# A change to a kernel

A Trainium2 kernel in raw Bass. Each change is traced through the code before it is run; then its result is given, and at the end why.

## The inputs

The reference program's inputs, by name, type and shape:

~~~text
L0_attn_a_x: float32 [8, 512, 256]
L0_attn_a_Wq: float32 [256, 1024]
L0_attn_a_Wk: float32 [256, 2048]
L0_attn_a_Wv: float32 [256, 2048]
L0_attn_a_Wb: float32 [256, 16]
L0_attn_a_Wa: float32 [256, 8]
L0_attn_a_A_log: float32 [8]
L0_attn_a_dt_bias: float32 [8]
L0_attn_a_conv_q_w: float32 [1024, 1, 4]
L0_attn_a_conv_k_w: float32 [2048, 1, 4]
L0_attn_a_conv_v_w: float32 [2048, 1, 4]
L0_attn_a_Wg: float32 [256, 1024]
L0_attn_a_norm_w: float32 [128]
L0_attn_a_Wo: float32 [1024, 256]
L0_attn_b_Wq: float32 [256, 2048]
L0_attn_b_Wk: float32 [256, 512]
L0_attn_b_Wv: float32 [256, 512]
L0_attn_b_Wg: float32 [2048, 4]
L0_attn_b_Wd: float32 [512, 4]
L0_attn_b_Wo: float32 [2048, 256]
L0_ffn_W1: float32 [512, 256]
L0_ffn_b1: float32 [512]
L0_ffn_W2: float32 [512, 512]
L0_ffn_b2: float32 [512]
L0_ffn_W3: float32 [256, 512]
L0_ffn_b3: float32 [256]
~~~

## The kernel

This version passes the check below. Parts that the changes do not touch are left out, as marked.

~~~python
from contextlib import ExitStack
import numpy as np
import concourse.bass as bass
from concourse import mybir
ACT = mybir.ActivationFunctionType
ALU = mybir.AluOpType
F32 = mybir.dt.float32
F32R = mybir.dt.float32r
AX_X = mybir.AxisListType.X
P = 128
B, L, D = 8, 512, 256
KD = D // P
TT = L // P
H = 8
NJ = 2
C = 64
NC = L // C
CONV = 4
NAB = H * NJ + H
LN_EPS = 1e-5
NORM_GUARD = 1e-24
TINY = 1.17549435e-38
NEG = -1.0e30
HKV, G = 4, 4
UNREACHED = 1.0e28
LEVELS = (4, 5, 6)
SM = 1 << LEVELS[0]
# ... lines 28 to 53 left out
    lev = np.zeros((P, len(LEVELS), C), np.float32)
# ... lines 55 to 72 left out
        self.eng, self.sem, self.n, self.base = eng, sem, 0, 0
    def link(self, ins):
        self.n += 1
        ins.then_inc(self.sem, 1)
        self.eng.wait_ge(self.sem, self.base + self.n)
# ... lines 78 to 83 left out
def build_tables(nc, io, sems):
    BH = B * H
    with ExitStack() as ctx:
        def sb(name, shape, dtype=F32):
            return ctx.enter_context(nc.sbuf_tensor(name, shape, dtype))
# ... lines 89 to 131 left out
        def _(sp):
# ... lines 133 to 158 left out
            sp.dma_start(io["gd_d"], gd[:].rearrange("p k n -> p (k n)")).then_inc(s["t_out0"], 16)
            sp.wait_ge(s["t_glo"], 1)
            sp.dma_start(tab[C:P, :, 4, :], g_lo[:]).then_inc(s["t_move"], 16)
            sp.wait_ge(s["t_move"], 16)
# ... lines 163 to 169 stand in the diff
        def _(pool):
            nc.gpsimd.memset(eps[:], LN_EPS).then_inc(s["t_init"], 1)
            nc.gpsimd.memset(tab[:], 0.0).then_inc(s["t_init"], 1)
            for i, name in enumerate(("t_out0", "t_out1", "t_tr", "t_sig", "t_xlo")):
# ... lines 174 to 184 left out
                            mm = nc.tensor.transpose(ps_x[:, k, m * P:(m + 1) * P], xn[:, m, k * P:(k + 1) * P], cc["ident"])
# ... lines 186 to 240 left out
        def _(dve):
# ... lines 242 to 246 left out
            with dve.Fori(0, B // 2) as pair:
                for par in (0, 1):
# ... lines 249 to 260 left out
                    for m in range(TT):
                        ins = V.tensor_scalar(xn[:, m, :], x[par][:, m, :], mv[:, m, 0:1], rstd[:, m:m + 1], ALU.subtract, ALU.mult)
# ... lines 263 to 296 left out
K0, K1, V0, V1, QB, GB = range(6)
NB = 6
def delta_rule(nc, io, sems):
    with ExitStack() as ctx:
        def sb(name, shape, dtype=F32):
            return ctx.enter_context(nc.sbuf_tensor(name, shape, dtype))
# ... lines 303 to 306 left out
        HC = NC // 2
        QN = 4
        const = sb("g_const", [P, NCONST])
        cc = {k: const[:, lo:hi] for k, (lo, hi) in CONSTS.items()}
        levels = cc["levels"].rearrange("p (l n) -> p l n", l=len(LEVELS))
        norm_w = sb("g_norm_w", [P, 1])
# ... lines 313 to 315 left out
        taps = some(2, "g_taps", [P, 5, CONV])
        tab = some(2, "g_tab", [P, 5, NC])
        ctab = some(QN, "g_ctab", [P, 2, NC])
        conv = some(2, "g_conv", [P, L])
        kT = some(QN, "g_kT", [P, L, NJ])
        vT = sb("g_vT", [P, L, NJ])
        qT = sb("g_qT", [P, L])
# ... lines 323 to 338 stand in the diff
        rep = sb("g_rep", [P, 3, P], F32R)
        gsum = sb("g_gsum", [P, 2, NC, C], F32R)
        at = some(QN, "g_at", [P, NC, P])
        qg = some(2, "g_qg", [P, NC, P])
        gate = some(QN, "g_gate", [P, L])
        S = some(2, "g_S", [P, P])
        R = sb("g_R", [P, P])
        us = sb("g_us", [P, P])
        osq = sb("g_osq", [P, TT, P])
        oss, oden, osd, orec = (sb(f"g_{n}", [P, TT]) for n in ("oss", "oden", "osd", "orec"))
        on = sb("g_on", [P, TT, P])
        oT = sb("g_oT", [P, L])
# ... lines 351 to 354 left out
        tiny = sb("g_tiny", [P, 1])
        lev = ps("g_lev", [P, 2, HC, P])
        r = [ps(f"g_r{i}", [P, L]) for i in range(4)]
        chn = ps("g_chn", [P, TT, P])
# ... lines 359 to 366 stand in the diff
        def by_chunk(bank, n=P):
            return bank[:].rearrange("p (c n) -> p c n", n=n)
        def half(m, hf):
            return m[:, hf * HC:(hf + 1) * HC, :]
        def parity(m):
            return m[:].rearrange("p (c e) n -> p e c n", e=2)
        QUAD = [slice(i, i + 2 * SM) for i in range(0, P, 2 * SM)]
# ... lines 374 to 379 left out
        def chunks_of(name):
            ap = io[name]
            return bass.AP(tensor=ap.tensor, offset=ap.offset, ap=[[P, P], [P * P + P, NC], [1, P]])
        def blocks_of(name):
# ... lines 384 to 390 stand in the diff
            with eng.Fori(0, B // 2) as i:
                for j in (0, 1):
# ... lines 393 to 397 left out
        def _(sp):
# ... lines 399 to 407 left out
            def tables(u, par):
                sp.dma_start(tab[par][:].rearrange("p k c -> p (k c)"), io["tab_d"][:, bass.ds(u, 1), :].rearrange("p a k -> p (a k)")).then_inc(s[f"d_tab{par}"], 16)
            def weights(h):
                sp.dma_start(w_raw[:], io["w_heads"][h % H]).then_inc(s["d_wr"], 16)
            def tap_rows(h, par):
                sp.dma_start(taps[par][:], io["taps"][h % H]).then_inc(s[f"d_w{par}"], 16)
# ... lines 414 to 421 stand in the diff
                sp.dma_start(chunks_of("lower_d"), Lm[par][:]).then_inc(s["d_Ls"], 16)
                sp.wait_ge(s["d_Ls"], 16 * u + 16)
                sp.dma_start(small[:], blocks_of("lower_d")).then_inc(s["d_D"], 16)
# ... lines 425 to 435 stand in the diff
                sp.dma_start(parity(T)[:, 0], rows_T[:, 0]).then_inc(s["d_TU"], 16)
                for to, of in ((slice(0, C), slice(C, P)), (slice(C, P), slice(0, C))):
                    sp.dma_start(parity(T)[to, 1], rows_T[of, 1]).then_inc(s["d_TU"], 16)
                sp.wait_ge(s["d_u"], NC * u + NC)
                sp.dma_start(U[par][:], chunks_of("upp_d")).then_inc(s["d_TU"], 16)
# ... lines 441 to 446 stand in the diff
            sp.wait_ge(s["d_zero2"], 1)
            for name in ("low_d", "upp_d"):
                ap = io[name]
                zeros = bv[0][:].rearrange("p c n -> p (c n)")
                sp.dma_start(bass.AP(tensor=ap.tensor, offset=ap.offset, ap=[[NC * P, P], [1, NC * P]]), zeros).then_inc(s["d_blank"], 16)
                sp.dma_start(bass.AP(tensor=ap.tensor, offset=ap.offset + NC * P * P, ap=[[NC, P], [1, NC]]), zeros[:, 0:NC]).then_inc(s["d_blank"], 16)
            sp.wait_ge(s["d_blank"], 64)
            units(sp, turn)
            for u in (UNITS, UNITS + 1, UNITS + 2):
                store(u)
# ... lines 457 to 462 stand in the diff
        def _(pe):
            M = nc.tensor
            ident = cc["ident"]
            def project(u, par, n, pieces=(0, 1)):
                terms = [(a[par], c, k) for k in range(KD) for a, c in ((w_hi, x_hi), (w_hi, x_lo), (w_lo, x_hi))]
# ... lines 468 to 474 stand in the diff
                dst = by_chunk(bank)
                for c in range(n):
                    if ready and c == n - 1:
                        ready()
                    mm = M.transpose(dst[:, c, :], src(c), ident)
                mm.then_inc(sem, 1)
            def have_inverse(u, own):
                pe.wait_ge(s["d_TU"], 64 * u + 1)
# ... lines 483 to 489 stand in the diff
                pe.wait_ge(s["d_U"], NLV * u + li + 2)
            def nu_small(u, o):
                for p in range(HC):
# ... lines 493 to 516 left out
            def un_mid(u):
                for p in range(HC):
                    for c in (2 * p, 2 * p + 1):
                        for i in (0, 2):
                            a, h = QUAD[i], QUAD[home(i, c)]
                            mm = M.matmul(lev[a, c % 2, p, 6 * SM:8 * SM], T[h, c, a], nu1[h, c, :], start=True, stop=True)
                mm.then_inc(s["d_un"], 1)
            def nu_last(u, o):
# ... lines 525 to 539 stand in the diff
                M.matmul(dm_b[:], rep[:, 1, :], gsum[:, 1], start=True, stop=True).then_inc(s["d_dm"], 1)
            def spread_read(u):
                M.matmul(dmt_b[:], rep[:, 2, :], gsum[:, 0], start=True, stop=True).then_inc(s["d_dm"], 1)
            def spread_start(u):
                pe.wait_ge(s["d_exp"], 3 * u + 1)
                M.matmul(gam_b[:], rep[:, 0, :], gsum[:, 0], start=True, stop=True).then_inc(s["d_dm"], 1)
            def chain_ks(u, q, c):
                pe.wait_ge(s["d_S"], (NC - 1) * u + c)
                keys = kT[(q + 2) % QN][:].rearrange("p (c t) j -> p c (t j)", c=NC)
# ... lines 549 to 555 stand in the diff
                M.matmul(chn[:, 1, :], U[par][:, c, :], bv[par][:, 0, :] if c == 0 else R[:], start=True, stop=True).then_inc(s["d_u"], 1)
# ... lines 557 to 572 stand in the diff
                    mm.then_inc(s["d_o"], 1)
            def turn(u, q, pair, b, hp, own=True, inverse=True):
                par = q % 2
                o = 1 - par
                made = u + 1 if inverse else u
                keys = lambda x: x[:].rearrange("p (c t) j -> p c (t j)", c=NC)
# ... lines 579 to 583 left out
                def read_out(hf):
                    dst = by_chunk(kq_b, C)
                    for c in range(hf * HC, (hf + 1) * HC):
# ... lines 587 to 660 stand in the diff
                chain_u(u, par, 6)
                if inverse:
# ... lines 663 to 668 stand in the diff
                chain_ks(u, q, 7)
                if inverse:
                    un_mid(u)
# ... lines 672 to 706 stand in the diff
            spread_end(0)
            spread_read(0)
            spread_start(0)
            pe.wait_ge(s["d_exp"], 3)
            pe.wait_ge(s["d_x"], 32)
# ... lines 712 to 717 stand in the diff
        @block.scalar
        def _(act):
            A = nc.scalar.activation
            def silu(u, q, n):
                act.wait_ge(s["d_conv"], 5 * u + TURN[n] + 2)
                dst = {K0: kT[q][:, :, 0], K1: kT[q][:, :, 1], V0: vT[:, :, 0], V1: vT[:, :, 1], QB: qT[:]}[n]
                if n == K0:
                    act.wait_ge(s["d_o"], u + 1)
# ... lines 726 to 746 stand in the diff
            def decay_read(u, par):
                act.wait_ge(s["d_dm"], 3 * u + 2)
                A(dmt[par][:].rearrange("p c n -> p (c n)"), dmt_b[:], ACT.Exp).then_inc(s["d_exp"], 1)
            def decay_start(u, par):
                act.wait_ge(s["d_dm"], 3 * u + 3)
                A(gam[par][:], gam_b[:], ACT.Exp).then_inc(s["d_exp"], 1)
            def squares(u, hf):
                act.wait_ge(s["d_ktr"], 2 * u + 1 + hf)
                for c in range(hf * HC, (hf + 1) * HC):
                    ins = A(sq[:, c, :], by_chunk(ktr_b[hf])[:, c - hf * HC, :], ACT.Square, accum_out=ss[:, c:c + 1])
                ins.then_inc(s["d_ksq"], 1)
            def turn(u, q, pair=None, b=None, hp=None, own=True, inverse=True):
# ... lines 759 to 774 stand in the diff
                if own:
# ... lines 776 to 815 stand in the diff
            decay_end(0)
            decay_read(0, 0)
# ... lines 818 to 823 stand in the diff
        @block.vector
# ... lines 825 to 832 stand in the diff
                    tap = taps[par][:, n, CONV - 1 - k:CONV - k]
                    if k == 1:
                        dve.wait_ge(s["d_tap"], 5 * u + TURN[n] + 1)
                    else:
                        dve.wait_ge(ch.sem, ch.base + conv_link[0])
                    ins = V.scalar_tensor_tensor(out=y[:, k:L], in0=x[:, 0:L - k], scalar=tap, in1=y[:, k:L], op0=ALU.mult, op1=ALU.add)
                    if k < CONV - 1:
                        conv_link[0] = ch.mark(ins)
# ... lines 841 to 863 stand in the diff
                    to = parity(U[o])[QUAD[i], :, :, QUAD[i + 1]]
                    ins = V.tensor_tensor(to, to, lev[QUAD[i], :, :, 6 * SM:8 * SM], ALU.add)
                ins.then_inc(s["d_U"], 1)
# ... lines 867 to 873 stand in the diff
                                       op0=ALU.mult, op1=ALU.add).then_inc(s["d_R"], 1)
            def chain_S(u, q, c):
                dve.wait_ge(s["d_ds"], (NC - 1) * u + c + 1)
                if c == 0:
                    ins = V.tensor_copy(S[1][:], chn[:, 2, :])
                else:
                    ins = V.scalar_tensor_tensor(out=S[(c + 1) % 2][:], in0=S[c % 2][:], scalar=ctab[(q + 2) % QN][:, 1, c:c + 1], in1=chn[:, 2, :],
                                                 op0=ALU.mult, op1=ALU.add)
                ins.then_inc(s["d_S"], 1)
            def lower(u, par, hf):
                if hf == 0:
                    dve.wait_ge(s["d_dp"], 2 * u + 2)
                dve.wait_ge(s["d_gram"], 2 * u + 1 + hf)
                V.tensor_tensor(parity(Lm[par])[:, hf].rearrange("p c (t j) -> p c t j", j=NJ), lev[:, hf].rearrange("p c (t j) -> p c t j", j=NJ),
                                parity(dm)[:, hf].unsqueeze(3).to_broadcast([P, HC, C, NJ]), ALU.mult).then_inc(s["d_L"], 1)
            def end_keys(u, q, hf):
                V.tensor_tensor(half(kend[q], hf), by_chunk(ktr_b[hf]), tab[q % 2][:, 3, hf * HC:(hf + 1) * HC].unsqueeze(2).to_broadcast([P, HC, P]),
# ... lines 891 to 991 stand in the diff
                V.memset(t[:], 0.0)
# ... lines 993 to 995 left out
            V.tensor_copy(nu0[:, :, 0:SM], cc["first"].unsqueeze(1).to_broadcast([P, NC, SM]))
            V.tensor_copy(rep[:], const[:, CONSTS["ones"][0]:CONSTS["gt_rep"][1]].rearrange("p (n k) -> p n k", n=3)).then_inc(s["d_rep"], 1)
# ... lines 998 to 1003 stand in the diff
        @block.gpsimd
        def _(pool):
            G = nc.gpsimd
# ... lines 1007 to 1020 left out
                G.tensor_tensor(lo, raw, hi, ALU.subtract).then_inc(s["d_wlo"], 1)
# ... lines 1022 to 1051 left out
                G.tensor_tensor(own_half(qg[par]), span(qT), span(gam[par]), ALU.mult).then_inc(s["d_qg"], 1)
# ... lines 1053 to 1058 left out
            G.tensor_tensor(w_lo[0][:], w_raw[:], w_hi[0][:], ALU.subtract).then_inc(s["d_wlo"], 1)
# ... lines 1060 to 1067 left out
            sums(0, 0, 0)
            units(pool, turn)
# ... lines 1070 to 1076 stand in the diff
        def sb(name, shape, dtype=F32):
            return ctx.enter_context(nc.sbuf_tensor(f"{p}_{name}", shape, dtype))
# ... lines 1079 to 1083 left out
        ident = sb("ident", [P, P])
# ... lines 1085 to 1091 left out
        oT = sb("oT", [P, H, L]) if delta_out else None
# ... lines 1093 to 1106 left out
        flat = lambda t: t[:].rearrange("p k n -> p (k n)")
        assert N1 == N2 == 4
        weights = ([(wo, raw_a, "wo_in")] if delta_out else []) + [(w1, raw_1, "w1_in"), (w2, raw_a, "w2_in"), (w3, raw_3, "w3_in")]
# ... lines 1110 to 1302 left out
        def _(dve):
            V = nc.vector
            ch = Chain(dve, s["dve"])
            ADD = 2 if delta_out else 0
# ... lines 1307 to 1386 left out
        def _(pool):
            G = nc.gpsimd
# ... lines 1389 to 1404 left out
def attention(nc, io, sems, src, dst):
    with ExitStack() as ctx:
        def sb(name, shape, dtype=F32):
            return ctx.enter_context(nc.sbuf_tensor(f"a_{name}", shape, dtype))
# ... lines 1409 to 1415 left out
        ident = cc["ident"]
# ... lines 1417 to 1420 left out
        LAST = B * HKV - 1
# ... lines 1422 to 1443 left out
        oT = two("oT", [P, G, L])
# ... lines 1445 to 1584 left out
            def values(t, n, g, bp, fresh=False):
                j = G * t + g
                pe.wait_ge(s["pta"], 2 * j + 2)
                pe.wait_ge(s["ptv"], j + 1)
                if not fresh:
                    pe.wait_ge(s["oT"], j)
                at = slice(n * P, (n + 1) * P)
                for k in range(TT):
                    mm = M.matmul(out[:, k * P:L], v[bp][:, k, at], pt[g % 2][:, first[k]:first[k] + L - k * P], start=(k == 0), stop=(k == TT - 1))
                mm.then_inc(s["pv"], 1)
# ... lines 1595 to 1808 left out
        def _(dve):
# ... lines 1810 to 1812 left out
            PER, PRO = 3 * G, 7
# ... lines 1814 to 1861 left out
                V.tensor_tensor(q_lo[g % 2][:], pa[:], q_hi[g % 2][:], ALU.subtract).then_inc(s["qT"], 1)
# ... lines 1863 to 1890 left out
                V.tensor_tensor(oT[tp_][:, g, :], out[:], tl[tp_][:], ALU.add).then_inc(s["oT"], 1)
# ... lines 1892 to 2013 left out
                Gp.tensor_tensor(dg[:], cc["ident"].unsqueeze(1).to_broadcast([P, TAIL, P]), fl[:].unsqueeze(2).to_broadcast([P, TAIL, P]),
                                 ALU.mult).then_inc(s["dg"], 1)
# ... lines 2016 to 2048 left out
def kernel(**inputs):
# ... lines 2050 to 2058 left out
    def taps(w):
# ... lines 2060 to 2071 left out
        "taps": and_first(np.concatenate([taps(a["conv_k_w"]), taps(a["conv_v_w"]), taps(a["conv_q_w"])], axis=2)),
# ... lines 2073 to 2081 left out
    io = {k: nc.dram_tensor(k, v.shape, mybir.dt.from_np(v.dtype), kind="ExternalInput").ap() for k, v in arrays.items()}
    io["xs_d"] = nc.dram_tensor("xs_d", (B + 1, 2, P, KD * L), F32).ap()
# ... lines 2084 to 2090 stand in the diff
    io["x2_d"] = nc.dram_tensor("x2_d", (B, L, D), F32).ap()
    io["out"] = nc.dram_tensor("out", (B, L, D), F32, kind="ExternalOutput").ap()
# ... lines 2093 to 2095 left out
~~~

## The check

Each version is built for the chip and then run in the instruction-level simulator with its race detector on. The run must end, and the outputs must be finite and agree with the reference within bounds. A version can fail by a data race, a semaphore race, a deadlock, NaN or inf, wrong values, a read of memory that it has not written, or a refusal by the build. The simulator fills memory that was never written with NaN and refuses most reads of bytes that still belong to an earlier tile.

## Change 1, to the kernel above

~~~diff
--- before.py
+++ after.py
@@ -163,7 +163,7 @@
             sp.wait_ge(s["t_tab"], 1)
             flat = tab[:].rearrange("p h k c -> p h (k c)")
             sp.dma_start(io["tab_d"][:, 0:BH, :], flat).then_inc(s["t_out0"], 16)
-            sp.dma_start(io["tab_d"][:, BH:BH + 1, :], flat[:, 0:1, :]).then_inc(s["t_out0"], 16)
+            sp.dma_start(io["tab_d"][:, BH:BH + 2, :], flat[:, 0:2, :]).then_inc(s["t_out0"], 16)
             sp.wait_ge(s["t_out0"], 32 * (B // 2) + 48 + 1)
             sp.wait_ge(s["t_out1"], 32 * (B // 2) + 32 + 1)
         @block.gpsimd
@@ -323,16 +323,15 @@
         sq = sb("g_sq", [P, NC, P])
         sqq = sb("g_sqq", [P, TT, P])
         ss, rk2, rk, bk2, bk = (sb(f"g_{n}", [P, NC]) for n in ("ss", "rk2", "rk", "bk2", "bk"))
-        ssq = sb("g_ssq", [P, TT])
+        ssq, floor = sb("g_ssq", [P, TT]), sb("g_floor", [P, TT])
         qden = some(QN, "g_qden", [P, TT])
         kend = some(QN, "g_kend", [P, NC, P])
         bv = some(2, "g_bv", [P, NC, P])
         U = some(2, "g_U", [P, NC, P])
         T = sb("g_T", [P, NC, P])
-        T2 = sb("g_T2", [P, HC, C])
         Lm = some(2, "g_L", [P, NC, P])
         nu0, nu1 = sb("g_nu0", [P, NC, 2 * SM]), sb("g_nu1", [P, NC, 2 * SM])
-        nu2 = sb("g_nu2", [P, HC, C])
+        last = sb("g_last", [P, 2, HC, C])
         dm = sb("g_dm", [P, NC, C])
         dmt = some(2, "g_dmt", [P, NC, C])
         gam = some(2, "g_gam", [P, L])
@@ -359,8 +358,10 @@
         ob = ps("g_ob", [P, TT, P])
         s = sems
         UNITS = B * H
-        BANK = {K0: r[0], K1: r[1], V0: r[2], QB: r[3], V1: r[2], GB: r[3]}
-        TURN = {K0: 0, K1: 1, V0: 2, QB: 3, V1: 4, GB: 5}
+        gate_b = lev[:, 1].rearrange("p c n -> p (c n)")
+        BANK = {K0: r[0][:], K1: r[1][:], V0: r[2][:], QB: r[3][:], V1: r[2][:], GB: gate_b}
+        TURN = {K0: 0, K1: 1, V0: 2, QB: 3, V1: 4}
+        PROJ = {K0: 0, K1: 1, V0: 2, GB: 3, QB: 4, V1: 5}
         ktr_b, vtr_b = (r[0], r[1]), (r[2], r[3])
         kq_b, qtr_b = r[0], r[1]
         dm_b, dmt_b, gam_b = r[3], r[2], r[3]
@@ -384,7 +385,7 @@
             ap = io[name]
             return bass.AP(tensor=ap.tensor, offset=ap.offset, ap=[[SM * P + SM, NSM], [P, SM], [1, SM]])
         NLV = len(LEVELS)
-        START = {"d_proj": 1, "d_conv": 1, "d_silu": 2, "d_gate": 2, "d_store": 1, "d_kend": 2, "d_qg": 1, "d_at": 1, "d_on": 1,
+        START = {"d_proj": 1, "d_conv": 1, "d_silu": 2, "d_gate": 2, "d_store": 1, "d_kend": 2, "d_qg": 2, "d_at": 1, "d_on": 1,
                  "d_oT": 1, "d_U": 1, "d_L": 2, "d_bv": 2, "d_qsq": 1, "d_o": 2, "d_TU": 1, "d_zero": 1}
         block = ctx.enter_context(nc.Block())
         def units(eng, turn):
@@ -414,8 +415,6 @@
             def turn(u, q, pair, b, hp):
                 par = q % 2
                 store(u)
-                sp.wait_ge(s["d_bv"], 2 * u + 2)
-                tables(u + 1, 1 - par)
                 sp.wait_ge(s["d_conv"], 5 * u + 1)
                 tap_rows(hp * QN + q + 1, 1 - par)
                 sp.wait_ge(s["d_L"], 2 * u + 4)
@@ -425,11 +424,13 @@
                 if hp * QN + q == H - 1:
                     sp.wait_ge(s["d_proj"], NB * u + NB + 1)
                     rows(b + 1)
+                sp.wait_ge(s["d_wlo"], u + 2)
+                weights(hp * QN + q + 2)
+                sp.wait_ge(s["d_bv"], 2 * u + 4)
+                tables(u + 2, par)
                 sp.wait_ge(s["d_X"], u + 1)
                 for i, name in enumerate(("low_d", "upp_d")):
                     sp.dma_start(blocks_of(name), inv[:, i]).then_inc(s["d_XT"], 16)
-                sp.wait_ge(s["d_wlo"], u + 2)
-                weights(hp * QN + q + 2)
                 sp.wait_ge(s["d_un"], NLV * u + NLV - 1)
                 sp.wait_ge(s["d_XT"], 32 * u + 32)
                 rows_T = chunks_of("low_d").rearrange("p (c e) n -> p e c n", e=2)
@@ -441,6 +442,7 @@
             weights(0)
             tap_rows(0, 0)
             tables(0, 0)
+            tables(1, 1)
             rows(0)
             sp.wait_ge(s["d_wlo"], 1)
             weights(1)
@@ -457,6 +459,7 @@
             sp.wait_ge(s["d_w0"], 16 * (UNITS // 2 + 1))
             sp.wait_ge(s["d_wr"], 16 * (UNITS + 2))
             sp.wait_ge(s["d_tab0"], 16 * (UNITS // 2 + 1))
+            sp.wait_ge(s["d_tab1"], 16 * (UNITS // 2 + 1))
             sp.wait_ge(s["d_x"], 32 * (B + 1))
             sp.wait_ge(s["d_store"], 16 * (UNITS + 3) + 1)
         @block.tensor
@@ -468,7 +471,7 @@
                 for i, (a, c, k) in enumerate(terms):
                     if k not in pieces:
                         continue
-                    mm = M.matmul(BANK[n][:], a[:, k, n, :], c[:, k, :], start=(i == 0), stop=(i == len(terms) - 1))
+                    mm = M.matmul(BANK[n], a[:, k, n, :], c[:, k, :], start=(i == 0), stop=(i == len(terms) - 1))
                 if KD - 1 in pieces:
                     mm.then_inc(s["d_proj"], 1)
             def transposes(bank, src, n, sem, ready=None):
@@ -483,7 +486,7 @@
                 if own:
                     pe.wait_ge(s["d_L"], 2 * u + 4)
             def have_mask(u, li):
-                pe.wait_ge(s["d_nus"], NLV * u + li + 1)
+                pe.wait_ge(s["d_nus"], 2 * u + li + 1)
             def have_copy(u, li):
                 pe.wait_ge(s["d_Tc"], 2 * u + li + 1)
             def have_U(u, li):
@@ -525,15 +528,14 @@
                 for p in range(HC):
                     for e in (0, 1):
                         c, h = 2 * p + e, slice(e * C, (e + 1) * C)
-                        turned = M.matmul(lev[h, 0, p, 0:C], U[o][0:C, c, 0:C], ident[0:C, 0:C], start=True, stop=True)
+                        M.matmul(lev[h, 0, p, 0:C], U[o][0:C, c, 0:C], ident[0:C, 0:C], start=True, stop=True)
                         mm = M.matmul(lev[h, 1, p, C:P], Lm[o][C:P, c, 0:C], U[o][C:P, c, C:P], start=True, stop=True)
-                turned.then_inc(s["d_T"], 1)
                 mm.then_inc(s["d_nu"], 1)
             def un_last(u):
                 for p in range(HC):
                     for e in (0, 1):
                         h = slice(e * C, (e + 1) * C)
-                        mm = M.matmul(lev[0:C, e, p, 0:C], T2[h, p, :], nu2[h, p, :], start=True, stop=True)
+                        mm = M.matmul(lev[0:C, e, p, 0:C], last[h, 0, p, :], last[h, 1, p, :], start=True, stop=True)
                 mm.then_inc(s["d_un"], 1)
             def spread_end(u):
                 pe.wait_ge(s["d_gm"], u + 1)
@@ -549,7 +551,6 @@
                 M.matmul(chn[:, 0, :], keys[:, c, :], S[c % 2][:], start=True, stop=True).then_inc(s["d_ks"], 1)
             def chain_u(u, par, c):
                 if c == 0:
-                    pe.wait_ge(s["d_oT"], u + 1)
                     pe.wait_ge(s["d_U"], NLV * u + 1)
                 else:
                     pe.wait_ge(s["d_R"], (NC - 1) * u + c)
@@ -557,16 +558,17 @@
             def chain_s(u, q, c, made, ready=None):
                 if c == 0:
                     pe.wait_ge(s["d_kend"], 2 * made - 1)
-                    pe.wait_ge(s["d_qg"], made)
                     pe.wait_ge(s["d_at"], made)
-                    pe.wait_ge(s["d_on"], u + 1)
                 pe.wait_ge(s["d_us"], NC * u + c + 1)
                 if c < NC - 1:
                     M.matmul(chn[:, 2, :], kend[(q + 2) % QN][:, c, :], us[:], start=True, stop=True).then_inc(s["d_ds"], 1)
                 dst = ob[:, c // 2, :]
+                if c == 0:
+                    pe.wait_ge(s["d_qg"], u + 1)
+                    pe.wait_ge(s["d_oT"], u + 1)
                 mm = M.matmul(dst, at[(q + 2) % QN][:, c, :], us[:], start=(c % 2 == 0), stop=False)
                 if ready is not None:
-                    have_mask(u, ready)
+                    ready()
                 if c:
                     mm = M.matmul(dst, qg[q % 2][:, c, :], S[c % 2][:], start=False, stop=(c % 2 == 1))
                 if c == NC - 1:
@@ -587,74 +589,75 @@
                         mm = M.matmul(dst[:, c, :], keys(kT[q])[:, c, :], qT[:, c * C:(c + 1) * C], start=True, stop=True)
                     return mm
                 if own:
-                    pe.wait_ge(s["d_qsq"], u + 1)
-                    project(u, par, K1)
-                chain_u(u, par, 0)
-                if own:
-                    pe.wait_ge(s["d_bv"], 2 * u + 1)
-                    project(u, par, V0, (0,))
+                    project(u, par, V0, (1,))
                 chain_s(u, q, 0, made)
                 if own:
-                    project(u, par, V0, (1,))
+                    project(u, par, GB, (0,))
                 chain_ks(u, q, 1)
+                if own:
+                    project(u, par, GB, (1,))
+                chain_u(u, par, 1)
                 if own:
                     pe.wait_ge(s["d_bv"], 2 * u + 2)
                     project(u, par, QB, (0,))
-                chain_u(u, par, 1)
+                chain_s(u, q, 1, made)
                 if own:
                     project(u, par, QB, (1,))
-                chain_s(u, q, 1, made)
+                chain_ks(u, q, 2)
                 if own:
                     pe.wait_ge(s["d_silu"], 5 * u + 4)
                     transposes(ktr_b[0], lambda c: keys(kT[q])[:, c, :], HC, s["d_ktr"])
-                chain_ks(u, q, 2)
+                chain_u(u, par, 2)
                 if own:
                     transposes(ktr_b[1], lambda c: keys(kT[q])[:, HC + c, :], HC, s["d_ktr"])
-                chain_u(u, par, 2)
+                chain_s(u, q, 2, made)
                 if own:
                     gram(0)
-                chain_s(u, q, 2, made)
-                if own:
+                chain_ks(u, q, 3)
+                if own:
+                    pe.wait_ge(s["d_gate"], u + 3)
                     gram(1)
-                chain_ks(u, q, 3)
+                chain_u(u, par, 3)
                 if own:
                     pe.wait_ge(s["d_conv"], 5 * u + 4)
                     project(u, par, V1, (0,))
-                chain_u(u, par, 3)
+                chain_s(u, q, 3, made)
                 if own:
                     project(u, par, V1, (1,))
-                chain_s(u, q, 3, made)
-                if own:
-                    pe.wait_ge(s["d_conv"], 5 * u + 5)
-                    project(u, par, GB, (0,))
                 chain_ks(u, q, 4)
-                if own:
-                    project(u, par, GB, (1,))
-                chain_u(u, par, 4)
                 if own:
                     pe.wait_ge(s["d_silu"], 5 * u + 6)
                     pe.wait_ge(s["d_kend"], 2 * u + 3)
                     pe.wait_ge(s["d_ksq"], 2 * u + 1)
                     read_out(0)
-                chain_s(u, q, 4, made)
+                chain_u(u, par, 4)
                 if own:
                     read_out(1).then_inc(s["d_kq"], 1)
-                if inverse:
-                    have_inverse(u, own)
-                chain_ks(u, q, 5)
+                chain_s(u, q, 4, made, (lambda: have_inverse(u, own)) if inverse else None)
                 if inverse:
                     nu_small(u, o)
+                chain_ks(u, q, 5)
+                if own:
+                    pe.wait_ge(s["d_kend"], 2 * u + 4)
+                    pe.wait_ge(s["d_ksq"], 2 * u + 2)
+                    transposes(qtr_b, lambda m: qT[:, m * P:(m + 1) * P], TT, s["d_qtr"])
+                if inverse:
+                    have_mask(u, 0)
                 chain_u(u, par, 5)
-                if own:
-                    pe.wait_ge(s["d_gate"], u + 3)
-                    spread_end(u + 1)
-                chain_s(u, q, 5, made, 0 if inverse else None)
                 if inverse:
                     un_small(u)
+                chain_s(u, q, 5, made)
+                if own:
+                    pe.wait_ge(s["d_conv"], 5 * u + 6)
+                    spread_end(u + 1)
+                    spread_read(u + 1)
                 chain_ks(u, q, 6)
                 if own:
-                    pe.wait_ge(s["d_conv"], 5 * u + 6)
-                    spread_read(u + 1)
+                    if hp * QN + q == H - 1:
+                        pe.wait_ge(s["d_x"], 32 * b + 64)
+                    pe.wait_ge(s["d_wlo"], u + 2)
+                    pe.wait_ge(s["d_at"], u + 2)
+                    project(u + 1, 1 - par, K0, (0,))
                 if inverse:
                     have_U(u, 0)
                     have_copy(u, 0)
@@ -663,6 +666,7 @@
                     nu_mid(u, o)
                 chain_s(u, q, 6, made)
                 if own:
+                    project(u + 1, 1 - par, K0, (1,))
                     spread_start(u + 1)
                 if inverse:
                     have_mask(u, 1)
@@ -672,35 +676,31 @@
                 chain_u(u, par, 7)
                 if own:
                     pe.wait_ge(s["d_silu"], 5 * u + 7)
+                    pe.wait_ge(s["d_exp"], 3 * u + 5)
+                    transposes(vtr_b[0], lambda c: keys(vT)[:, c, :], HC, s["d_vtr"])
                     pe.wait_ge(s["d_exp"], 3 * u + 6)
-                    transposes(vtr_b[0], lambda c: keys(vT)[:, c, :], HC, s["d_vtr"])
-                chain_s(u, q, 7, made)
-                if own:
-                    transposes(vtr_b[1], lambda c: keys(vT)[:, HC + c, :], HC, s["d_vtr"], lambda: have_U(u, 1))
-                elif inverse:
-                    have_U(u, 1)
+                    transposes(vtr_b[1], lambda c: keys(vT)[:, HC + c, :], HC, s["d_vtr"])
+                chain_s(u, q, 7, made, (lambda: have_U(u, 1)) if inverse else None)
                 if inverse:
                     nu_last(u, o)
                 if own:
-                    pe.wait_ge(s["d_kend"], 2 * u + 4)
-                    pe.wait_ge(s["d_ksq"], 2 * u + 2)
-                    transposes(qtr_b, lambda m: qT[:, m * P:(m + 1) * P], TT, s["d_qtr"])
-                    if hp * QN + q == H - 1:
-                        pe.wait_ge(s["d_x"], 32 * b + 64)
-                    pe.wait_ge(s["d_wlo"], u + 2)
-                    pe.wait_ge(s["d_at"], u + 2)
-                    project(u + 1, 1 - par, K0, (0,))
+                    pe.wait_ge(s["d_qsq"], u + 2)
+                    project(u + 1, 1 - par, K1, (0,))
                 if inverse:
                     have_copy(u, 1)
-                    have_mask(u, 2)
-                if own:
-                    project(u + 1, 1 - par, K0, (1,))
+                if own:
+                    project(u + 1, 1 - par, K1, (1,))
                 if inverse:
                     un_last(u)
+                if own:
+                    pe.wait_ge(s["d_bv"], 2 * u + 3)
+                    project(u + 1, 1 - par, V0, (0,))
                 pe.wait_ge(s["d_on"], u + 2)
                 for m in range(TT):
-                    mm = M.transpose(chn[:, m, :], on[:, m, :], ident)
+                    mm = M.transpose(ob[:, m, :], on[:, m, :], ident)
                 mm.then_inc(s["d_ot"], 1)
+                if inverse:
+                    chain_u(u + 1, 1 - par, 0)
             pe.wait_ge(s["d_const"], 32)
             pe.wait_ge(s["d_zero"], 1)
             pe.wait_ge(s["d_rep"], 1)
@@ -712,6 +712,10 @@
             pe.wait_ge(s["d_wlo"], 1)
             pe.wait_ge(s["d_at"], 1)
             project(0, 0, K0)
+            project(0, 0, K1)
+            pe.wait_ge(s["d_bv"], 1)
+            project(0, 0, V0, (0,))
+            chain_u(0, 0, 0)
             units(pe, turn)
             turn(UNITS, 0, None, None, None, own=False)
             turn(UNITS + 1, 1, None, None, None, own=False, inverse=False)
@@ -726,21 +730,29 @@
                 A(dst, conv[TURN[n] % 2][:], ACT.Silu).then_inc(s["d_silu"], 1)
             def first_tap(u, par, n):
                 act.wait_ge(s["d_silu"], 5 * u + TURN[n] + 1)
-                act.wait_ge(s["d_proj"], NB * u + 1 + TURN[n] + 1)
-                A(conv[TURN[n] % 2][:], BANK[n][:], ACT.Copy, scale=taps[par][:, n, CONV - 1:CONV]).then_inc(s["d_tap"], 1)
+                act.wait_ge(s["d_proj"], NB * u + 1 + PROJ[n] + 1)
+                A(conv[TURN[n] % 2][:], BANK[n], ACT.Copy, scale=taps[par][:, n, CONV - 1:CONV]).then_inc(s["d_tap"], 1)
             def copy_u(u, c):
                 act.wait_ge(s["d_u"], NC * u + c + 1)
                 A(us[:], chn[:, 1, :], ACT.Copy).then_inc(s["d_us"], 1)
+            def mask_small(u):
+                act.wait_ge(s["d_nu"], NLV * u + 1)
+                A(parity(nu0)[:, :, :, SM:2 * SM], lev[:, :, :, 0:SM], ACT.Copy, scale=levels[:, 0, 0:1]).then_inc(s["d_nus"], 1)
+            def mask_mid(u):
+                act.wait_ge(s["d_nu"], NLV * u + 2)
+                A(parity(nu1), lev[:, :, :, 4 * SM:6 * SM], ACT.Copy, scale=levels[:, 1, 0:1]).then_inc(s["d_nus"], 1)
             def copy_small(u):
-                act.wait_ge(s["d_U0"], u + 1)
+                act.wait_ge(s["d_un"], NLV * u + 1)
                 for q in (0, 2):
                     ap = T[QUAD[q], :, QUAD[q].start:QUAD[q].start + SM]
                     dst = bass.AP(tensor=ap.tensor, offset=ap.offset, ap=[list(ap.ap[0]), [2 * P, HC], [P + (C if q == 0 else -C), 2], [1, SM]])
                     ins = A(dst, lev[QUAD[q], 0, :, 2 * SM:4 * SM].rearrange("p c (e n) -> p c e n", e=2), ACT.Copy)
                 ins.then_inc(s["d_Tc"], 1)
-            def copy_turned(u):
-                act.wait_ge(s["d_T"], u + 1)
-                A(T2[:], lev[:, 0, :, 0:C], ACT.Copy).then_inc(s["d_Tc"], 1)
+            def copy_last(u):
+                act.wait_ge(s["d_nu"], NLV * u + 3)
+                ap = lev[:, 0, :, 0:C]
+                both = bass.AP(tensor=ap.tensor, offset=ap.offset, ap=[list(ap.ap[0]), [HC * P + C, 2], [P, HC], [1, C]])
+                A(last[:], both, ACT.Copy, scale=-1.0).then_inc(s["d_Tc"], 1)
             def decay_end(u):
                 act.wait_ge(s["d_dm"], 3 * u + 1)
                 A(dm[:].rearrange("p c n -> p (c n)"), dm_b[:], ACT.Exp).then_inc(s["d_exp"], 1)
@@ -759,16 +771,19 @@
                 par = q % 2
                 copy_u(u, 0)
                 if own:
-                    first_tap(u, par, K1)
+                    A(tiny[:], tiny[:], ACT.Silu)
                     silu(u, q, K0)
                     first_tap(u, par, V0)
                 copy_u(u, 1)
                 if own:
+                    act.wait_ge(s["d_proj"], NB * u + 1 + PROJ[GB] + 1)
+                    act.wait_ge(s["d_oT"], u + 1)
+                    A(gate[q][:], gate_b, ACT.Silu).then_inc(s["d_gate"], 1)
                     silu(u, q, K1)
                     first_tap(u, par, QB)
+                copy_u(u, 2)
+                if own:
                     squares(u, 0)
-                copy_u(u, 2)
-                if own:
                     squares(u, 1)
                     silu(u, q, V0)
                 copy_u(u, 3)
@@ -776,40 +791,45 @@
                     silu(u, q, QB)
                     first_tap(u, par, V1)
                 copy_u(u, 4)
-                if own:
-                    act.wait_ge(s["d_proj"], NB * u + 1 + NB)
-                    act.wait_ge(s["d_oT"], u + 1)
-                    A(gate[q][:], BANK[GB][:], ACT.Silu).then_inc(s["d_gate"], 1)
+                if inverse:
+                    mask_small(u)
+                if own:
+                    silu(u, q, V1)
                 copy_u(u, 5)
-                if own:
-                    silu(u, q, V1)
-                    act.wait_ge(s["d_L"], 2 * u + 4)
-                    decay_end(u + 1)
-                if inverse:
-                    copy_small(u)
-                copy_u(u, 6)
-                if own:
-                    decay_read(u + 1, 1 - par)
-                    act.wait_ge(s["d_qg"], u + 1)
-                    decay_start(u + 1, 1 - par)
-                copy_u(u, 7)
-                if own:
-                    act.wait_ge(s["d_rk2"], u + 1)
-                    A(rk[:], rk2[:], ACT.Sqrt).then_inc(s["d_rk"], 1)
-                act.wait_ge(s["d_o"], u + 3)
-                A(osq[:], ob[:], ACT.Square).then_inc(s["d_osq"], 1)
-                if inverse:
-                    copy_turned(u)
-                act.wait_ge(s["d_oden"], u + 1)
-                A(osd[:], oden[:], ACT.Sqrt).then_inc(s["d_osd"], 1)
                 if own:
                     act.wait_ge(s["d_qtr"], u + 1)
                     for m in range(TT):
                         ins = A(sqq[:, m, :], by_chunk(qtr_b)[:, m, :], ACT.Square, accum_out=ssq[:, m:m + 1])
                     ins.then_inc(s["d_qsq"], 1)
+                if inverse:
+                    copy_small(u)
+                if own:
+                    act.wait_ge(s["d_L"], 2 * u + 4)
+                    decay_end(u + 1)
+                copy_u(u, 6)
+                if own:
+                    decay_read(u + 1, 1 - par)
+                if inverse:
+                    mask_mid(u)
+                if own:
+                    act.wait_ge(s["d_qg"], u + 2)
+                    decay_start(u + 1, 1 - par)
                     act.wait_ge(s[f"d_w{1 - par}"], 16 * (pair + par) + 16)
                     first_tap(u + 1, 1 - par, K0)
-                    A(tiny[:], tiny[:], ACT.Silu)
+                copy_u(u, 7)
+                if own:
+                    act.wait_ge(s["d_rk2"], u + 1)
+                    A(rk[:], rk2[:], ACT.Sqrt).then_inc(s["d_rk"], 1)
+                act.wait_ge(s["d_o"], u + 3)
+                for m in range(TT):
+                    ins = A(osq[:, m, :], ob[:, m, :], ACT.Square, accum_out=oss[:, m:m + 1])
+                ins.then_inc(s["d_osq"], 1)
+                if inverse:
+                    copy_last(u)
+                act.wait_ge(s["d_oden"], u + 1)
+                A(osd[:], oden[:], ACT.Sqrt).then_inc(s["d_osd"], 1)
+                if own:
+                    first_tap(u + 1, 1 - par, K1)
             act.wait_ge(s["d_wr"], 16)
             A(w_hi[0][:], w_raw[:], ACT.Copy).then_inc(s["d_whi"], 1)
             act.wait_ge(s["d_zero"], 1)
@@ -818,6 +838,7 @@
             decay_start(0, 0)
             act.wait_ge(s["d_w0"], 16)
             first_tap(0, 0, K0)
+            first_tap(0, 0, K1)
             units(act, turn)
             turn(UNITS, 0, own=False)
             turn(UNITS + 1, 1, own=False, inverse=False)
@@ -825,8 +846,8 @@
         def _(dve):
             V = nc.vector
             ch = Chain(dve, s["d_dve"])
-            PER, PRE = 14, 1
-            LAST = 2
+            PER, PRE, AFTER = 13, 3, 2
+            LAST = 1
             def convolve(u, par, n, first, last):
                 y, x = conv[TURN[n] % 2], BANK[n]
                 for k in range(first, last):
@@ -841,23 +862,11 @@
                     else:
                         ins.then_inc(s["d_conv"], 1)
             conv_link = [0]
-            def mask_small(u):
-                dve.wait_ge(s["d_nu"], NLV * u + 1)
-                V.tensor_tensor(parity(nu0)[:, :, :, SM:2 * SM], lev[:, :, :, 0:SM], levels[:, 0, 0:SM].unsqueeze(1).unsqueeze(1).to_broadcast([P, 2, HC, SM]),
-                                ALU.mult).then_inc(s["d_nus"], 1)
-            def mask_mid(u):
-                dve.wait_ge(s["d_nu"], NLV * u + 2)
-                V.tensor_tensor(parity(nu1), lev[:, :, :, 4 * SM:6 * SM], levels[:, 1, 0:2 * SM].unsqueeze(1).unsqueeze(1).to_broadcast([P, 2, HC, 2 * SM]),
-                                ALU.mult).then_inc(s["d_nus"], 1)
-            def mask_last(u):
-                dve.wait_ge(s["d_nu"], NLV * u + 3)
-                V.tensor_tensor(nu2[:], lev[:, 1, :, C:P], levels[:, 2, :].unsqueeze(1).to_broadcast([P, HC, C]), ALU.mult).then_inc(s["d_nus"], 1)
-            def add_small(u, o, quads, sem):
-                dve.wait_ge(s["d_un"], NLV * u + 1)
+            def add_small(u, o, quads):
                 for i in quads:
                     to = parity(U[o])[QUAD[i], :, :, QUAD[i].start + SM:QUAD[i].stop]
                     ins = V.tensor_tensor(to, to, lev[QUAD[i], :, :, SM:2 * SM], ALU.add)
-                ins.then_inc(s[sem], 1)
+                return ins
             def add_mid(u, o):
                 dve.wait_ge(s["d_un"], NLV * u + 2)
                 for i in (0, 2):
@@ -867,7 +876,7 @@
             def add_last(u, o):
                 dve.wait_ge(s["d_un"], NLV * u + 3)
                 to = parity(U[o])[0:C, :, :, C:P]
-                V.tensor_tensor(to, to, lev[0:C, :, :, 0:C], ALU.add).then_inc(s["d_U"], 1)
+                V.tensor_tensor(to, to, lev[0:C, :, :, 0:C], ALU.subtract).then_inc(s["d_U"], 1)
             def chain_R(u, q, c):
                 dve.wait_ge(s["d_ks"], (NC - 1) * u + c)
                 V.scalar_tensor_tensor(out=R[:], in0=chn[:, 0, :], scalar=ctab[(q + 2) % QN][:, 0, c:c + 1], in1=bv[q % 2][:, c, :],
@@ -891,101 +900,88 @@
                                 ALU.mult).then_inc(s["d_kend"], 1)
             def turn(u, q, pair=None, b=None, hp=None, own=True, inverse=True, base=None):
                 ch.turn(u * PER + PRE if base is None else base)
-                conv_link[0] = 0
+                conv_link[0] = -AFTER
                 par = q % 2
                 o = 1 - par
-                if own:
-                    convolve(u, par, K0, 2, 4)
-                    convolve(u, par, K1, 1, 2)
+                def values(hf):
+                    dve.wait_ge(s["d_vtr"], 2 * u + 1 + hf)
+                    V.tensor_tensor(half(bv[par], hf), by_chunk(vtr_b[hf]), bk[:, hf * HC:(hf + 1) * HC].unsqueeze(2).to_broadcast([P, HC, P]),
+                                    ALU.mult).then_inc(s["d_bv"], 1)
+                if own:
+                    convolve(u, par, K0, 2, 3)
                 chain_S(u, q, 0)
                 if own:
-                    convolve(u, par, K1, 2, 3)
+                    convolve(u, par, K0, 3, 4)
                 chain_R(u, q, 1)
                 if own:
-                    convolve(u, par, K1, 3, 4)
+                    convolve(u, par, K1, 1, 4)
+                chain_S(u, q, 1)
+                if own:
                     convolve(u, par, V0, 1, 2)
-                chain_S(u, q, 1)
-                if own:
-                    convolve(u, par, V0, 2, 3)
                 chain_R(u, q, 2)
                 if own:
-                    convolve(u, par, V0, 3, 4)
+                    convolve(u, par, V0, 2, 4)
+                chain_S(u, q, 2)
+                if own:
                     convolve(u, par, QB, 1, 2)
-                chain_S(u, q, 2)
+                chain_R(u, q, 3)
                 if own:
                     convolve(u, par, QB, 2, 3)
                     dve.wait_ge(s["d_ksq"], 2 * u + 2)
                     ch.link(V.tensor_scalar(ss[:], ss[:], NORM_GUARD, None, ALU.max))
                     V.reciprocal(rk2[:], ss[:]).then_inc(s["d_rk2"], 1)
-                chain_R(u, q, 3)
-                if own:
                     convolve(u, par, QB, 3, 4)
                     dve.wait_ge(s[f"d_tab{par}"], 16 * pair + 16)
                     end_keys(u, q, 0)
                 chain_S(u, q, 3)
                 if own:
+                    lower(u, par, 0)
+                chain_R(u, q, 4)
+                if own:
+                    lower(u, par, 1)
+                    convolve(u, par, V1, 1, 3)
+                chain_S(u, q, 4)
+                if own:
                     end_keys(u, q, 1)
-                chain_R(u, q, 4)
-                if own:
-                    lower(u, par, 0)
-                    lower(u, par, 1)
-                chain_S(u, q, 4)
-                if own:
-                    convolve(u, par, V1, 1, 2)
+                    convolve(u, par, V1, 3, 4)
                 chain_R(u, q, 5)
-                if own:
-                    convolve(u, par, V1, 2, 3)
-                if inverse:
-                    mask_small(u)
-                if own:
-                    convolve(u, par, V1, 3, 4)
-                chain_S(u, q, 5)
-                if inverse:
-                    add_small(u, o, (0, 2), "d_U0")
-                chain_R(u, q, 6)
-                if inverse:
-                    add_small(u, o, (1, 3), "d_U")
                 if own:
                     dve.wait_ge(s["d_kq"], u + 1)
                     dve.wait_ge(s["d_dp"], 2 * u + 1)
                     V.tensor_tensor(own_half(at[q]), pairs(by_chunk(kq_b, C)), pairs(dmt[par][:]), ALU.mult).then_inc(s["d_at"], 1)
                 if inverse:
-                    mask_mid(u)
+                    dve.wait_ge(s["d_un"], NLV * u + 1)
+                    add_small(u, o, (1, 3))
+                chain_S(u, q, 5)
+                if inverse:
+                    dve.wait_ge(s["d_Tc"], 2 * u + 1)
+                    add_small(u, o, (0, 2)).then_inc(s["d_U"], 1)
+                chain_R(u, q, 6)
                 chain_S(u, q, 6)
                 chain_R(u, q, 7)
                 if inverse:
                     add_mid(u, o)
                 if own:
+                    dve.wait_ge(s[f"d_w{1 - par}"], 16 * (pair + par) + 16)
+                    convolve(u + 1, 1 - par, K0, 1, 2)
                     dve.wait_ge(s["d_rk"], u + 1)
                     ch.link(V.tensor_tensor(bk[:], rk[:], tab[par][:, 0, :], ALU.mult))
-                def values(hf):
-                    dve.wait_ge(s["d_vtr"], 2 * u + 1 + hf)
-                    V.tensor_tensor(half(bv[par], hf), by_chunk(vtr_b[hf]), bk[:, hf * HC:(hf + 1) * HC].unsqueeze(2).to_broadcast([P, HC, P]),
-                                    ALU.mult).then_inc(s["d_bv"], 1)
-                if own:
                     values(0)
+                    values(1)
                 dve.wait_ge(s["d_osq"], u + 1)
-                ch.link(V.tensor_reduce(oss[:], osq[:], AX_X, ALU.add))
                 V.scalar_tensor_tensor(out=oden[:], in0=oss[:], scalar=1.0 / P, in1=qden[(q + 2) % QN][:], op0=ALU.mult, op1=ALU.add).then_inc(s["d_oden"], 1)
-                if own:
-                    values(1)
-                if inverse:
-                    mask_last(u)
                 dve.wait_ge(s["d_osd"], u + 1)
                 ch.link(V.reciprocal(orec[:], osd[:]))
                 V.tensor_tensor(on[:], ob[:], orec[:].unsqueeze(2).to_broadcast([P, TT, P]), ALU.mult).then_inc(s["d_on"], 1)
-                if own:
-                    dve.wait_ge(s[f"d_w{1 - par}"], 16 * (pair + par) + 16)
-                    convolve(u + 1, 1 - par, K0, 1, 2)
                 if inverse:
                     add_last(u, o)
                 dve.wait_ge(s["d_ot"], u + 1)
                 dve.wait_ge(s["d_store"], 16 * u + 17)
-                V.scalar_tensor_tensor(out=oT[:], in0=chn[:].rearrange("p m n -> p (m n)"), scalar=norm_w[:], in1=gate[(q + 2) % QN][:],
+                V.scalar_tensor_tensor(out=oT[:], in0=ob[:].rearrange("p m n -> p (m n)"), scalar=norm_w[:], in1=gate[(q + 2) % QN][:],
                                        op0=ALU.mult, op1=ALU.mult).then_inc(s["d_oT"], 1)
                 if own:
                     dve.wait_ge(s["d_qsq"], u + 2)
-                    V.tensor_scalar(qden[q][:], ssq[:], NORM_GUARD, P * LN_EPS, ALU.max, ALU.mult)
+                    V.scalar_tensor_tensor(out=qden[q][:], in0=ssq[:], scalar=NORM_GUARD, in1=floor[:], op0=ALU.max, op1=ALU.mult)
                 if own and PER != ch.n:
                     raise ValueError(f"links of one turn: {ch.n}")
             for t in (oT, *kT, *kend, *bv, *U):
@@ -998,6 +994,9 @@
             ch.turn(0)
             dve.wait_ge(s["d_w0"], 16)
             convolve(0, 0, K0, 1, 2)
+            ch.link(V.memset(floor[:], P * LN_EPS))
+            ch.link(V.memset(R[:], 0.0))
+            assert PRE == ch.n
             units(dve, turn)
             turn(UNITS, 0, own=False)
             turn(UNITS + 1, 1, own=False, inverse=False, base=UNITS * PER + PRE + LAST)
@@ -1070,7 +1069,7 @@
 D_SEMS = ["d_const", "d_zero", "d_zero2", "d_x", "d_w0", "d_w1", "d_wr", "d_whi", "d_wlo", "d_tab0", "d_tab1", "d_store", "d_blank", "d_Ls", "d_D", "d_X", "d_XT", "d_TU", "d_sub",
           "d_proj", "d_tap", "d_rep", "d_gm", "d_dm", "d_exp", "d_conv", "d_silu", "d_gate", "d_ktr", "d_ksq", "d_rk2", "d_rk",
           "d_qtr", "d_qsq", "d_vtr", "d_bv", "d_kq", "d_at", "d_gram", "d_L", "d_dp",
-          "d_kend", "d_qg", "d_nu", "d_nus", "d_un", "d_U", "d_U0", "d_T", "d_Tc",
+          "d_kend", "d_qg", "d_nu", "d_nus", "d_un", "d_U", "d_Tc",
           "d_ks", "d_R", "d_u", "d_us", "d_ds", "d_S", "d_o", "d_osq", "d_oden", "d_osd", "d_on", "d_ot", "d_oT", "d_dve"]
 def feed_forward(nc, io, sems, p, src, dst, delta_out):
     with ExitStack() as ctx:
@@ -2084,7 +2083,7 @@
     for name in ("lower_d", "low_d", "upp_d"):
         io[name] = nc.dram_tensor(name, (NC * (P * P + P),), F32).ap()
     io["keep_d"] = nc.dram_tensor("keep_d", (HKV * L,), F32).ap()
-    io["tab_d"] = nc.dram_tensor("tab_d", (P, B * H + 1, 5 * NC), F32).ap()
+    io["tab_d"] = nc.dram_tensor("tab_d", (P, B * H + 2, 5 * NC), F32).ap()
     io["gd_d"] = nc.dram_tensor("gd_d", (P, KD * 2 * HKV), F32).ap()
     io["oT_d"] = nc.dram_tensor("oT_d", (B * H + 3, P, L), F32).ap()
     io["x1_d"] = nc.dram_tensor("x1_d", (B, L, D), F32).ap()
~~~

### Trace

1. The diff in order.
- Table stage: `tab_d` gets a second padding row, `flat[:, 0:2, :]`; the DRAM shape grows to `B * H + 2`.
- SBUF: `T2` and `nu2` (HC*C each) go, `last` [P, 2, HC, C] and `floor` [P, TT] come.
- Banks: GB moves from `r[3]` to `lev[:, 1]`; `TURN` loses GB; `PROJ` is added; the projection order becomes K0, K1, V0, GB, QB, V1.
- `START["d_qg"]` goes 1 to 2.
- SP: `tables` is prefetched two units ahead, `weights` moves earlier.
- PE: new order; `have_mask` counts 2 per unit; `d_T` goes; `chain_u(u+1, ., 0)` sits at the turn's end; the output transpose goes to `ob`.
- ACT: masks and negated copies move here with `scale=`; accumulated squares feed `oss`; K1's first tap moves to the previous turn.
- DVE: masks leave, `add_last` subtracts, `PER`/`PRE`/`AFTER` change, `floor` and `R` memsets are added.
- Semaphores `d_U0` and `d_T` are removed.

2. Table rows. Unit u uses `tab[u % 2]`; the prologue loads 0 and 1, turn u loads u+2 into `par`. The last turn, 63, loads row 65, and the shape is 66 rows, so it is in bounds. Loads per parity: 1 + 32 = 33 = `UNITS // 2 + 1`, matching both final waits. The DVE wait `16 * pair + 16` for u = 2*pair + par is met by load number pair+1. The overwrite of `tab[par]` waits `d_bv >= 2u+4`: START 2 plus two `values` in turn u gives 2u+4, after `bk` and `end_keys` on DVE. Pool's reads of `tab` into `ctab` are in left-out lines and cannot be checked. The final `t_out0` wait count is unchanged because the DMA count is unchanged.

3. Projection counts. `d_proj` starts 1, prologue adds K0, K1 and V0's first half, which does not increment (`KD - 1 in pieces` is false). After the prologue the value is 3. ACT `first_tap(0, K0)` waits 0+1+0+1 = 2; K1 waits 3; V0 waits 4, met by piece 1 in turn 0; GB waits 5, QB 6, V1 7. In turn 0 K0 of unit 1 brings 8 = 6*1+1+0+1. Consistent. SP `rows` waits `NB*u+7`: all six of unit u, after which x is replaced. PE's wait `d_x` precedes K0 of u+1. Good.

4. Conv buffers. K0 → conv[0], K1 → conv[1], V0 → 0, QB → 1, V1 → 0, next K0 → 5*(u+1), conv[0]; TURN+parity: V1 (4) uses conv[0], and the next K0 (0) also conv[0]. `first_tap(n)` waits `d_silu >= 5u+TURN+1`. START `d_silu` is 2, so K0 of unit u needs 5u+1, one fewer than all silus of unit u-1 (5u+2). That would mean QB's silu finished but V1's need not... START 2, after u turns 2+5u. For K0, 5u+1 covers silus through QB of the previous unit; conv[0] was last read by V1's silu. ACT itself did that silu earlier in program order (`silu(u, q, V1)` after `copy_u(u, 4)`), and `turn` then calls many waits before the K0 tap. The chosen offset is the same engine two silus back in the old code too. The same-engine write after a read is ordered here by waits: the ACT instructions between include `decay_end`, whose increment PE's `spread_start` awaits, and `decay_start`, which waits for that matmul's `d_dm`. The K1 tap writes conv[1], last read by QB's silu, wait 5(u+1)+2 = all of unit u. Fine.

5. DVE links. `PER = 13`. Links counted in one turn: `convolve` marks for k=1,2 give two per conv: K0's k=2 (one), K1 2, V0 2, QB 2, V1 2, next K0 k=1 one: 10. Plus `ss` link, `bk` link, `orec` link: 13. Matches. `AFTER = 2`: K0's k=1 mark comes before the `bk` and `orec` links, so two later links; `conv_link = -AFTER` against the new base gives the mark's own value. Before, `LAST`-style value 0 meant it was the last link. In the prologue: K0 mark, then `floor` and `R` links: PRE 3, mark at 1 = 3-2. Right. `LAST` = 1: the own=False turn has only the `orec` link. Right.

6. Does the K0 k=1 convolve at the turn's end wait for ACT? `convolve(u+1, K0)` at k=1 waits `d_tap >= 5(u+1)+1`. ACT's K0 tap sits before `copy_u(u, 7)`. DVE has done `add_mid` before it; ACT needs `d_w`, `d_proj` K0 and `d_dm`. PE K0 piece 1 precedes `spread_start`. PE for `chain_u(7)` needs R 7, issued earlier. `mask_mid` on ACT needs `d_nu` mid, PE `nu_mid` needs `have_U(u,0)` from DVE, before chain_R 6. No cycle there.

7. K1's tap on ACT in turn u comes last, after `osd`. Does `d_proj` K1 wait on anything later? PE K1 needs `d_qsq >= u+2`, ACT done. V0 piece 0 writes `r[2]` after `d_bv >= 2u+3`; `r[2]` = vtr_b[0], read by `values(0)`. START 2 makes 2u+3 the first of turn u. Prologue `d_bv >= 1` is fine. K1 into `r[1]` overwrites `qtr_b`, read by `sqq`; ordered. K0 into `r[0]` after `d_at >= u+2`. QB into `r[3]` waits `d_bv 2u+2`, both of the previous turn.

8. GB in `lev[:, 1]` during turn u's start: previous users are `un_last(u-1)`, writing lev[0:C, e] for both e, read by `add_last(u-1)`. PE waits before GB? `chain_u(u, ., 0)` at the end of turn u-1 waits `d_U >= NLV*u+1`. START `d_U` 1, three per turn (`add_small` one, `add_mid`, `add_last`): after turn u-1 it is 3u+1. So `add_last(u-1)` is finished. Good. For the next user, `gram(1)` waits `d_gate >= u+3`: START 2 plus unit u's gate. `gram(0)` writes which bank? `lower` reads `lev[:, hf]`, so bank 0 for hf 0; its last readers also are finished.

9. `copy_last` reads lev[:,0,:,0:C] and lev[:,1,:,C:P] by stride `HC*P + C` = 4*128+64 = 576: from (0,·,0) to 512+64, bank 1 column C. Right. The mask −1 replaces `levels[:, 2, :]` on `nu2`; T2 is now also negated, so the product is T2ᵀ·nu2 with (-1)(-1)=+1 and no mask, and `add_last` subtracts. If the level-2 mask was −1 on every kept entry, the old result was T2·(−nu) added, equal to subtracting T2·nu. Consistent.

10. Masks in ACT: scale `levels[:, 0, 0:1]`, one value per partition, replacing a [P, SM] mask. Correct only if rows are constant over the columns; lines building `lev` are left out. For level 0, per-partition zero or −1 depends on the row's quad half, plausible; for mid likewise.

11. `add_small(1,3)` waits `d_un`, while ACT `copy_small` reads QUAD 0 and 2 in bank 0. Quads 1, 3 differ from 0, 2 in partitions, so no collision by the Trainium skill's bank × quadrant rule; (0, 2) waits `d_Tc`. `d_Tc`: 2u+1 small, 2u+2 last. `have_copy(u,1)` = 2u+2. Good. `d_nus`: 2 per unit; waits 2u+1, 2u+2. Good.

12. Output on `ob`. PE transposes write `ob` after `d_on >= u+2`; DVE reads `ob` at `oT`. The next `chain_s(u+1, 0)` waits `d_oT >= u+2` before the `at` matmul into `ob`. ACT `osq` waits `d_o`. Bank safe. `chain_u(u+1,0)` writes `chn[:,1]`, whose bank nobody else reads then; `chain_S(u,6)` was finished before R 7.

13. Could `chain_u(u+1, 0)` at the end of turn u deadlock? It needs `add_last(u)`, which precedes DVE's wait on `d_ot`, and `U` from PE's `un_last`; both come earlier. It writes chn while ACT's `copy_u(u, 7)` is long done via `d_us`. It increments `d_u` to 8u+9; SP's wait `d_u >= 8u+8` is for U[par]'s reads and still holds. It reads `bv[1-par][:,0]`, written by `values` a turn earlier. In turn UNITS, inverse=True, chain_u(65) follows; turn 65 has inverse=False. Total chain_u(·,0): prologue 0, then 1..65. Right.

14. `R` memset to zero and `floor`: `floor` is linked and then read. `scalar_tensor_tensor` on `ssq` with max then mult is legal on DVE. `d_qg` START 2: PE waits u+1, ACT waits u+2 before overwriting `gam[1-par]`. Pool increments one per own turn; after turn u it is u+3, so u+2 is turn u-1's, which read `gam[1-par]`. PE's u+1 at turn u covers START plus turns 0..u-2, but reads `qg[par]`, written in turn u-2. `qg[par]`'s overwrite by Pool in turn u is guarded in left-out lines.

15. `spread_read` writes `r[2]` after V1's conv (5u+6 = START 1+5 convs). `spread_end` writes `r[3]`: QB's conv is earlier. `spread_start` into `r[3]` waits `d_exp 3u+4`. `vtr` waits 3u+5 for `r[2]`, 3u+6 for `r[3]`. All close.

16. Forecast: the riskiest new access is GB in `lev[:, 1]`, closed by the `d_U >= NLV*u+1` wait in the preceding `chain_u`. What remains open is the mask-as-scale in left-out lines and Pool's unprinted waits. The version is expected to pass.

Verdict before the run: it passes the check (chance of passing: 77 in 100).

### Result

The version failed with a data race.

~~~text
RaceCondition: Single-core race (core 0)
WRITE(g_qT) without proper synchronization with prior op READ(g_qT) which is Pool instruction #102, but this WRITE is only synchronized with Pool instructions through #70.
Prior Instruction I-13865 :  PL TensorTensor wait:S[d_o]>=R[Pool_tmp_13862] out=[dt.float32@g_qg0_set:[[1024, 128], [256, 4], [192, 2], [1, 64]]] in=[dt.float32@g_qT_set:[[512, 128], [1, 512]], dt.float32@g_gam0_set:[[512, 128], [1, 512]]] op=AluOpType.mult  update:S[d_qg]++1
Current Instruction I-8216 : ACT Activation wait:S[d_conv]>=R[Activation_tmp_8213] out=[dt.float32@g_qT_set:[[512, 128], [1, 512]]] in=[dt.float32@g_conv1_set:[[512, 128], [1, 512]], 0, 1, 0] func=ActivationFunctionType.Silu  update:S[d_silu]++1
~~~

## Trying a fix

The message says that ACT's `Silu` write of `g_qT` is synchronized with Pool only through #70, while Pool #102, the `qg` product that increments `d_qg`, still reads `g_qT`. In turn u, `silu(u, q, QB)` overwrites `qT`, which unit u-1's product reads. Formerly PE's `d_qg` wait at `made`, u+1 with START 1, covered units 0 to u-1 and reached ACT through `copy_u`. The change makes START 2 and PE's wait u+1, so only unit u-2 is covered; ACT's own u+2 wait in `decay_start` follows the write. A repair can order `qT`'s write after 2 + u increments. Placing that wait in `silu` for QB keeps PE's relaxed wait. `gam` already has its wait, and `qg[par]`'s reader needs only unit u-2.

~~~diff
--- before.py
+++ after.py
@@ -728,4 +728,6 @@
                 if n == K0:
                     act.wait_ge(s["d_o"], u + 1)
+                if n == QB:
+                    act.wait_ge(s["d_qg"], u + 2)
                 A(dst, conv[TURN[n] % 2][:], ACT.Silu).then_inc(s["d_silu"], 1)
             def first_tap(u, par, n):
~~~

At QB in turn u the wait asks for the two START increments and units 0 to u-1, so the last reader of `qT` has finished. Unit u's increment needs the new `qT` and comes after the wait, so no semaphore race is expected. The awaited product likely needs only turn u-1's `d_o`, which gives no cycle. The count of DVE links and the memory are untouched. The risk left is another race behind this one, most likely Pool's unprinted reads of `tab`. Chance of passing: 80 in 100.

The patched version stopped with an error in the simulator.

~~~text
RuntimeError: I-16717: start=True matmul into f_hid0 clears the has_written bits of its PSUM bank on partitions 0-127 while an accumulation group is still open there (no stop=True yet): that group's next start=False matmul would overwrite its partial sums instead of accumulating
~~~

### A second try, on top of the first

The first try's fault is gone: the run no longer stops at `g_qT` but at a second fault that it hid. The message says that I-16717, a `start=True` matmul into `f_hid0`, finds a group still open in its PSUM bank. The name likely belongs to `feed_forward`, whose PSUM lines are left out, so the sharing of a bank is likely too. In `delta_rule`, the change ends each own turn with `project(u + 1, 1 - par, V0, (0,))`, whose matmuls have `start` but no `stop`; piece 1 stands under `if own` in the next turn. After turn 63 comes `turn(UNITS, 0, ..., own=False)`, so V0's group in `r[2]` never closes. K0 and K1 run both pieces. A repair must issue piece 1 once after `units(pe, turn)`, because the loop body cannot single out its last unit.

~~~diff
--- before.py
+++ after.py
@@ -718,4 +718,5 @@
             chain_u(0, 0, 0)
             units(pe, turn)
+            project(UNITS, 0, V0, (1,))
             turn(UNITS, 0, None, None, None, own=False)
             turn(UNITS + 1, 1, None, None, None, own=False, inverse=False)
~~~

Piece 1 ends with `stop=True` on the same bank, so V0's group closes before the next stage. Its parity is 0, the one that turn 63 used as `1 - par`, and its weights and x were already awaited for K0. The turns without `own` use no `r[2]`. It adds one `d_proj` increment, ordered after every counted one, so waits for at least a count stay safe. A later stage or Pool's unprinted reads could still show another fault. Chance of passing: 84 in 100.

The patched version passed the check.

The run confirms both edits together, not on a chip. The new `d_qg` wait cures the race. The first cause places the old wait "in `decay_start`"; it stands in ACT's `turn`, before that call, and is now redundant. V0's piece 1 closes the group, but nothing reads its result, so the second edit quiets the check and changes no output. It is one repair and not, as the second try has it, the only one: with both halves in one turn, as before the change, no group would cross into the tail. Bank sharing and Pool's `d_o` timing were guesses at left-out lines.

## Why change 1 failed

One rule decides the race: a buffer may be overwritten only when the write is ordered, directly or through other engines, after its last reader. Before the change, PE's wait for `made` in `chain_s` did this for `qT`, at one remove, through the later matmul that `copy_u(u, 1)` awaits.

The second fault has its own rule, which is the simulator's: for matmuls issued as in this kernel, each accumulation group that a `start=True` opens needs its `stop=True` before another `start=True` uses the same bank and quadrants. Before the change, both halves of `project(u, par, V0, ...)` stood in one turn, each under an `if own:`, so no group crossed into the tail.

For the race a chip would be exposed too: the Trainium skill's overview calls unsynced concurrent access to the same memory a real hazard between independent engines. Wrong values depend on timing; not run. The open group is different: by the skill's PSUM page, the closing flag has no observable effect on hardware, and V0's abandoned sum was never resumed or read, so its lost bits would harm no result.

The trace in hindsight. Step 14 went wrong. It computed correctly that "PE's u+1 at turn u covers START plus turns 0..u-2" and that ACT's u+2 is turn u-1's, then tested these only against `gam` and `qg`. It never asked what else the old `d_qg` wait protected. Listing the operands of Pool's printed line, then finding `dst = {... QB: qT[:]}` in `silu`, shows the gap; step 4 visited the silus but checked only the `conv` buffers.

Step 3 counted V0's halves but did not follow them to the tail: turn UNITS - 1 starts V0's group for unit UNITS, and with `if own:` nothing in turn UNITS finishes it. The second run stopped at an open group, and the patched version, which closes V0's, passed.

Step 16 closed on GB in `lev[:, 1]` and so ranked the wrong access as riskiest. The recounts in steps 2, 5 and 8 hold.

To carry over. When a wait is loosened by a turn or moved, list every operand of the instruction that increments that semaphore, single-copy inputs such as `qT` above all, and check that each buffer's next writer still follows a wait that counts the last reader. When work is split across turns, follow the first half of the last unit into the tail and check that something finishes it.
